# A change to a kernel

A Trainium2 kernel in raw Bass. Each change is traced through the code before it is run; then its result is given, and at the end why.

## The inputs

From the reference program:

~~~python
kernel_name = 'mk_flamingo_gated_d1_seqx_r8_a0ae12'
~~~

The reference program's inputs, by name, type and shape:

~~~text
x: float32 [16, 64, 256]
ctx_2048: float32 [16, 64, 256]
g_xattn: float32 [1]
g_ffn: float32 [1]
L0_xattn_Wq: float32 [64, 64]
L0_xattn_bq: float32 [64]
L0_xattn_Wk: float32 [64, 64]
L0_xattn_bk: float32 [64]
L0_xattn_Wv: float32 [64, 64]
L0_xattn_bv: float32 [64]
L0_xattn_Wo: float32 [64, 64]
L0_xattn_bo: float32 [64]
L0_ffn_w_gating: float32 [2, 256, 1024]
L0_ffn_w_linear: float32 [1024, 256]
~~~

## The kernel

This version passes the check below. Parts that the changes do not touch are left out, as marked.

~~~python
from contextlib import ExitStack
import numpy as np
import concourse.bass as bass
from concourse import mybir
ALU = mybir.AluOpType
ACT = mybir.ActivationFunctionType
AX = mybir.AxisListType
F32 = mybir.dt.float32
BF16 = mybir.dt.bfloat16
I32 = mybir.dt.int32
I16 = mybir.dt.int16
B, CH, T = 16, 64, 256
H, D = 8, 8
HID = 1024
P = 128
TILES = B // 2
UNITS = 2 * H
KC = T // P
EPS = 1e-5
SCORE_SCALE = 1.0 / float(np.sqrt(np.float32(D)))
Q_TERMS = (0, 0, 0, 1, 1, 2)
K_TERMS = (0, 1, 2, 0, 1, 0)
# ... lines 23 to 28 stand in the diff
E4M3_MAGIC = 1.5 * 2.0 ** 20
E4M3_MIN_NORMAL = 2.0 ** -6
# ... lines 31 to 33 left out
def rope_tables():
    theta = (1.0 / np.float32(10000.0) ** (np.arange(0, D // 2, 2, dtype=np.float32) / np.float32(D // 2)))
# ... lines 36 to 44 left out
def flamingo_layer(nc, x, ctx, g_xattn, g_ffn, w_heads, b_heads, wo_bv, w_gating, w_linear, cos_sin, ident, out):
# ... lines 46 to 48 left out
    parts_dram = nc.dram_tensor("parts_dram", (2, 2, P, TERMS, T), BF16, kind="Internal").ap()
    max_dram = nc.dram_tensor("max_dram", (2, 2, 2, UNITS, P), BF16, kind="Internal").ap()
    with ExitStack() as stack:
        def sb(name, shape, dt):
            return stack.enter_context(nc.sbuf_tensor(name, shape, dt))
        def sem(name):
            return stack.enter_context(nc.semaphore(name))
        x_sb = sb("x_sb", [P, TILES * T], F32)
# ... lines 57 to 60 left out
        w_out = sb("w_out", [P, CH + 1], F32)
        w_o, bv_sb = w_out[:, 0:CH], w_out[:, CH:CH + 1]
        rope_sb = sb("rope_sb", [P, 2, T], F32)
        ident_f = sb("ident_f", [P, P], F32)
        ident_b = sb("ident_b", [P, P], BF16)
        b_proj = sb("b_proj", [P, 5], F32)
        gates = sb("gates", [P, 2], F32)
# ... lines 68 to 73 stand in the diff
        norm1 = [sb(f"norm1_{n}", [P, TILES], F32) for n in range(4)]
        stats2 = sb("stats2", [P, 6], F32)
        moments2 = sb("moments2", [P, 2], F32)
        norm2 = [sb(f"norm2_{n}", [P, 1], F32) for n in range(4)]
# ... lines 78 to 83 left out
        parts = sb("parts", [P, 3, 2 * T], BF16)
        q_exp = [sb(f"q_exp{p}", [P, UNITS * T], BF16) for p in range(2)]
# ... lines 86 to 95 stand in the diff
        xn2_pow = sb("xn2_pow", [P, T], F32)
        xn2_sum = sb("xn2_sum", [P, T], F32)
        xn_b = sb("xn_b", [P, TILES * T], BF16)
        xn_t = sb("xn_t", [P, 2, KC, HALF], BF16)
        w_stage = sb("w_stage", [P, 2 * HID], F32)
        w_pow = sb("w_pow", [P, 2 * HID], F32)
        w_sum = sb("w_sum", [P, 2 * HID], F32)
# ... lines 103 to 114 stand in the diff
        max_ps = [bank(f"max_ps{n}") for n in range(2)]
        pv_ps = [bank(f"pv_ps{n}") for n in range(2)]
# ... lines 117 to 123 stand in the diff
        x_loaded = sem("x_loaded")
        w_loaded = sem("w_loaded")
        consts_loaded = sem("consts_loaded")
        g_loaded = sem("g_loaded")
        wts_loaded = sem("wts_loaded")
        wts_pow = sem("wts_pow")
        wts_sum = sem("wts_sum")
        wts_ready = sem("wts_ready")
        zeroed_v = sem("zeroed_v")
        zeroed_p = sem("zeroed_p")
        gates_ready = sem("gates_ready")
# ... lines 135 to 143 left out
        v_ready = sem("v_ready")
# ... lines 145 to 152 left out
        expanded = [sem(f"expanded{s}") for s in range(2)]
# ... lines 154 to 159 stand in the diff
        scores_done = sem("scores_done")
        exp_done = sem("exp_done")
        pv_done = sem("pv_done")
        ot_ready = sem("ot_ready")
        inv_ready = sem("inv_ready")
        scaled = sem("scaled")
        onorm_ready = sem("onorm_ready")
        wo_done = sem("wo_done")
        y_ready = sem("y_ready")
        x1_ready = sem("x1_ready")
        ln2 = sem("ln2")
        xn2_ready = sem("xn2_ready")
# ... lines 172 to 175 left out
        up_done = sem("up_done")
        gelu_ready = sem("gelu_ready")
        act_ready = sem("act_ready")
        act8_ready = sem("act8_ready")
        down_done = sem("down_done")
        ffnb_ready = sem("ffnb_ready")
        out_ready = sem("out_ready")
        out_stored = sem("out_stored")
        W_DMAS = 5
        CONST_DMAS = 5
# ... lines 186 to 192 stand in the diff
            eng.wait_ge(s, count)
        def cols(i, n):
            return bass.ds(i * n, n)
# ... lines 196 to 205 left out
        def is_step(k, *steps):
            return isinstance(k, int) and k in steps
        def rsqrt_start(eng, s, count, moments, norm):
            value, half, y, _ = norm
            eng.tensor_scalar(value, moments, EPS, None, ALU.add).then_inc(s, 1)
            eng.tensor_scalar(half, moments, EPS, -0.5, ALU.add, ALU.mult).then_inc(s, 1)
            eng.wait_ge(s, count + 1)
            eng.tensor_scalar(y.bitcast(I32), value.bitcast(I32), 1, None, ALU.logical_shift_right).then_inc(s, 1)
            eng.wait_ge(s, count + 3)
            eng.tensor_scalar(y.bitcast(I32), y.bitcast(I32), -1.0, float(0x5F3759DF), ALU.mult, ALU.add).then_inc(s, 1)
        def rsqrt_newton(eng, s, count, norm):
            _, half, y, work = norm
            eng.wait_ge(s, count)
            if y.shape[1] == 1:
                eng.scalar_tensor_tensor(work, y, y, half, ALU.mult, ALU.mult).then_inc(s, 1)
                eng.wait_ge(s, count + 1)
            else:
                eng.tensor_tensor(work, y, y, ALU.mult).then_inc(s, 1)
                eng.wait_ge(s, count + 1)
                count += 1
                eng.tensor_tensor(work, work, half, ALU.mult).then_inc(s, 1)
                eng.wait_ge(s, count + 1)
            eng.scalar_tensor_tensor(y, work, 1.5, y, ALU.add, ALU.mult).then_inc(s, 1)
        block = stack.enter_context(nc.Block())
        @block.sync
        def _(sp):
            def load_tiles(dst, src, first, last, loaded):
                for s in range(2):
                    sp.dma_start(dst[64 * s:64 * s + 64, first * T:last * T].rearrange("c (i t) -> c i t", t=T),
                                 src[s][:, first:last, :]).then_inc(loaded, 16)
            load_tiles(x_sb, x_tiles, 0, 1, x0_loaded)
# ... lines 237 to 250 stand in the diff
            def send_out(i, p):
                part_sems = (part0_ready, part1_ready, part2_ready)
                for part, (first, count) in enumerate(((0, 3), (3, 2), (5, 1))):
                    sp.wait_ge(part_sems[part], i + 1)
                    src = parts[:, part:part + 1, 0:T].broadcast_to((P, count, T))
                    sp.dma_start(parts_dram[p, 0][:, first:first + count, :], src).then_inc(parts_stored, 16)
                for first, count in ((0, 3), (3, 2), (5, 1)):
# ... lines 258 to 284 left out
            run_steps(sp, step)
            for i in range(TILES):
                sp.wait_ge(out_ready, i + 1)
                for s in range(2):
                    sp.dma_start(out_tiles[s][:, i, :], x_sb[64 * s:64 * s + 64, i * T:(i + 1) * T]).then_inc(
                        out_stored, 16)
# ... lines 291 to 296 stand in the diff
            pool.wait_ge(zeroed_p, 3)
            nc.gpsimd.memset(k_exp[1][MAX_ROW:MAX_ROW + 2, :].bitcast(F32), BF16_ONES).then_inc(zeroed_p, 1)
            def load_weights(n):
                wait(pool, wts_sum, n)
                if n < 2:
                    src = w_gating[n].rearrange("(c p) f -> p c f", p=P)
                    stage = w_stage[:].rearrange("p (c f) -> p c f", c=KC)
                else:
                    src = w_linear.rearrange("(f p) t -> p f t", p=P)
                    stage = w_stage[:].rearrange("p (f t) -> p f t", t=T)
                pool.dma_start(stage, src).then_inc(wts_loaded, 16)
            def add_weights(n):
                pool.wait_ge(wts_pow, 2 * n + 2)
                wait(pool, wts_ready, n)
                nc.gpsimd.tensor_tensor(w_sum[:], w_stage[:], w_pow[:], ALU.add).then_inc(wts_sum, 1)
            def round_weights(n):
                pool.wait_ge(wts_sum, n + 1)
                nc.gpsimd.tensor_tensor((w_gate8, w_up8, w_down8)[n][:], w_sum[:], w_pow[:],
                                        ALU.subtract).then_inc(wts_ready, 1)
            def split_parts(i):
                pool.wait_ge(qk_ready, i + 1)
                pool.wait_ge(part0_ready, i + 1)
                wait(pool, part2_ready, i)
                wait(pool, part1_ready, i)
                nc.gpsimd.tensor_tensor(left1[:], qk[:], parts[:, 0, :], ALU.subtract).then_inc(left_ready, 1)
                pool.wait_ge(left_ready, i + 1)
# ... lines 323 to 336 stand in the diff
                wait(pool, left_ready, i)
                wait(pool, part0_ready, i)
# ... lines 339 to 344 stand in the diff
                                        ALU.add).then_inc(x1_ready, 1)
            def round_second(i):
                pool.wait_ge(xn2_ready, 3 * i + 3)
                wait(pool, xnb_ready, i)
                nc.gpsimd.tensor_tensor(xn2_sum[:], xn2[:], xn2_pow[:], ALU.add).then_inc(xn2_summed, 1)
                pool.wait_ge(xn2_summed, i + 1)
                nc.gpsimd.tensor_tensor(xn_b[:, cols(i, T)], xn2_sum[:], xn2_pow[:],
                                        ALU.subtract).then_inc(xnb_ready, 1)
            load_weights(0)
            pool.wait_ge(zeroed_p, 4)
            pool.wait_ge(w_loaded, 16 * W_DMAS)
# ... lines 356 to 387 stand in the diff
            w_blocks = w_proj[:].rearrange("c (n d) -> c n d", d=P)
            for s in range(2):
                act.dma_start(w_blocks[64 * s:64 * s + 64, :, 64 * s:64 * s + 64], w_heads).then_inc(w_loaded, 16)
# ... lines 391 to 406 stand in the diff
                    gates_ready, 1)
                act.wait_ge(gates_ready, 2)
                nc.scalar.activation(gated_bo[:], out_bias[:], ACT.Copy, scale=tanh_g[:, 0:1]).then_inc(
                    gates_ready, 1)
            def take_rope(i, direct):
                src, dst = (misc_b, rope_a) if direct else (misc_a, rope_b)
# ... lines 413 to 430 left out
            def take_part1(i):
                act.wait_ge(left_ready, i + 1)
                nc.scalar.copy(parts[:, 1, :], left1[:]).then_inc(part1_ready, 1)
            def take_y(i):
                act.wait_ge(wo_done, i + 1)
                wait(act, x1_ready, i)
                if is_step(i, 0):
# ... lines 438 to 443 stand in the diff
                nc.scalar.copy(xn_t[:, first // 4, :, at], turned_rows(bank)[:, :, at]).then_inc(xt_ready, 1)
            def step(k, par, project, split, maxima, exps, finish):
                for u in range(UNITS):
                    if exps:
                        act.wait_ge(scores_done, UNITS * k + u + 1)
# ... lines 449 to 454 stand in the diff
                        take_part1(k + 2)
                    if u == 5 and is_step(k, -2):
                        take_bias()
                    if u == 6 and maxima:
# ... lines 459 to 506 stand in the diff
                    nc.vector.bn_stats(stats[:, i, :], x_sb[:, i * T:(i + 1) * T]).then_inc(ln1, 1)
                for n, i in enumerate(tiles):
                    dve.wait_ge(ln1, base + n + 1)
                    nc.vector.bn_aggr(moments[:, i, :], stats[:, i, :]).then_inc(ln1, 1)
                dve.wait_ge(ln1, base + 2 * count)
                norm = [n[:, first:first + count] for n in norm1]
# ... lines 513 to 516 left out
                base += 2 * count + 4 + steps * NEWTON_STEPS
                dve.wait_ge(ln1, base)
                for i in tiles:
                    nc.vector.tensor_scalar(xn_sb[:, i * T:(i + 1) * T], x_sb[:, i * T:(i + 1) * T],
                                            moments[:, i, 0:1], norm1[2][:, i:i + 1], ALU.subtract,
                                            ALU.mult).then_inc(xn_ready, 1)
# ... lines 523 to 528 stand in the diff
                nc.vector.memset(v_ext[p][:], 0.0).then_inc(zeroed_v, 1)
            dve.wait_ge(zeroed_v, 6)
            for p in range(2):
                pairs = v_ext[p][:].rearrange("p (n b) r -> p n b r", b=2)
                for hl in range(2):
# ... lines 534 to 587 stand in the diff
                nc.vector.tensor_scalar(w_pow[:].bitcast(I32), w_stage[:].bitcast(I32), F32_EXPONENT, None,
                                        ALU.bitwise_and).then_inc(wts_pow, 1)
                dve.wait_ge(wts_pow, 2 * n + 1)
                nc.vector.tensor_scalar(w_pow[:], w_pow[:], E4M3_MAGIC, E4M3_MAGIC * E4M3_MIN_NORMAL, ALU.mult,
                                        ALU.max).then_inc(wts_pow, 1)
            def step(k, par, project, split, maxima, exps, finish):
                for u in range(UNITS):
                    if maxima:
                        i = k + 1
# ... lines 597 to 668 stand in the diff
            def project_bias():
                pe.wait_ge(consts_loaded, 16 * CONST_DMAS)
                pe.wait_ge(zeroed_v, 11)
                pe.wait_ge(rope_done, 4)
                for s in range(2):
                    mm = nc.tensor.matmul(misc_b[64 * s:64 * s + 64, 0:1], w_o, bv_sb, start=True, stop=True)
# ... lines 675 to 697 left out
            def scores(i, p, u):
                wait(pe, exp_done, UNITS * i + u - 1)
                at = (u // H * H + HEAD_ORDER[u % H]) * T
                for c in range(KC):
                    mm = nc.tensor.matmul(exp_ps[u % 2][:, c * T:(c + 1) * T], k_exp[p][:, at + c * P:at + (c + 1) * P],
                                          q_exp[p][:, at:at + T], start=True, stop=True)
                mm.then_inc(scores_done, 1)
            def weigh(i, p, n):
                s, hl = n // 2, n % 2
# ... lines 707 to 727 stand in the diff
                mm.then_inc(wo_done, 1)
            def turn_rows(bank, first, count):
                pe.wait_ge(xnb_ready, first + count)
                for c in range(KC):
                    for i in range(first, first + count):
                        mm = nc.tensor.transpose(turned_rows(bank)[:, c, i % 4 * P:(i % 4 + 1) * P],
                                                 xn_b[:, i * T + c * P:i * T + (c + 1) * P], ident_b[:])
                mm.then_inc(xt_done, 1)
            def step(k, par, project, split, maxima, exps, finish):
                def capped(i, by):
                    return by * (min(i, TILES - 1) + 1) if isinstance(i, int) else by * (i + 1)
                if is_step(k, -2):
                    project_bias()
                for u in range(UNITS):
                    if maxima:
                        if u % H == 0:
                            pe.wait_ge(expanded[u // H], EXPANDED * (k + 2))
                        maximum_scores(k + 1, 1 - par, u)
                    if exps:
                        if u % H == 0:
                            pe.wait_ge(max_loaded[u // H], 16 * (k + 1))
# ... lines 749 to 794 stand in the diff
            pe.wait_ge(wts_ready, 2)
            pe.wait_ge(xt_ready, 1)
# ... lines 797 to 824 stand in the diff
    from concourse.bass_utils import run_bass_kernel_spmd
# ... lines 826 to 831 left out
    heads = (L0_xattn_Wq, np.asarray(L0_xattn_Wq)[partner], L0_xattn_Wk, np.asarray(L0_xattn_Wk)[partner], L0_xattn_Wv)
# ... lines 833 to 848 left out
~~~

## The check

Each version is built for the chip and then run in the instruction-level simulator with its race detector on. The run must end, and the outputs must be finite and agree with the reference within bounds. A version can fail by a data race, a semaphore race, a deadlock, NaN or inf, wrong values, a read of memory that it has not written, or a refusal by the build. The simulator fills memory that was never written with NaN and refuses most reads of bytes that still belong to an earlier tile. The race detector takes semaphore waits and drains, with what follows from them, as order. Queue order serves between TensorE's matmuls and transposes, except in the row-tile case below; on another engine it does not order a compute instruction's write after an earlier compute instruction's read, whatever the distance. It also counts as data races, when nothing orders them, two engines on one PSUM bank and 32-partition quadrant, reads included; two matmuls from different row tiles of one tiling mode into one bank and quadrant; and two Pool instructions in which different Q7 cores both read or both write the same 16 partitions, the cores being counted from each operand's start partition. A wait on an engine's compute instruction covers its earlier compute instructions. Most reads of SBUF or PSUM bytes last written under another tensor's name are refused, padding included.

## Change 1, to the kernel above

~~~diff
--- before.py
+++ after.py
@@ -23,6 +23,7 @@
 TERMS = len(Q_TERMS)
 MAX_ROW = 64
 F_CH = HID // P
+PAIRS = F_CH // 2
 ROWS = TILES * P
 HALF = ROWS // 2
 HEAD_ORDER = (0, 2, 4, 6, 1, 3, 5, 7)
@@ -68,6 +69,7 @@
         tanh_g = sb("tanh_g", [P, 2], F32)
         out_bias = sb("out_bias", [P, 1], F32)
         gated_bo = sb("gated_bo", [P, 1], F32)
+        one_and_half = sb("one_and_half", [P, 1], F32)
         zero_rows = sb("zero_rows", [2, H * T], BF16)
         stats = sb("stats", [P, TILES, 6], F32)
         moments = sb("moments", [P, TILES, 2], F32)
@@ -86,10 +88,11 @@
         k_exp = [sb(f"k_exp{p}", [P, UNITS * T], BF16) for p in range(2)]
         v_ext = [sb(f"v_ext{p}", [P, KC * 2 * H, 32], F32) for p in range(2)]
         max_cols = sb("max_cols", [P, 2, UNITS], F32)
-        max_rows = sb("max_rows", [UNITS, 2, 2, P], BF16)
+        max_parts = sb("max_parts", [P, 2, 2, UNITS], BF16)
+        max_rows = sb("max_rows", [2 * UNITS, 2, P], BF16)
         probs = sb("probs", [P, 8, KC * T], F32)
         o_t = sb("o_t", [P, 2, T], F32)
-        inv_sum = sb("inv_sum", [P, 2, 16], F32)
+        inv_sum = sb("inv_sum", [P, 2 * T // 32, 2], F32)
         o_norm = sb("o_norm", [P, 2, T], F32)
         attn_y = sb("attn_y", [P, T], F32)
         xn2 = sb("xn2", [P, T], F32)
@@ -103,12 +106,13 @@
         w_gate8 = sb("w_gate8", [P, KC * HID], BF16)
         w_up8 = sb("w_up8", [P, KC * HID], BF16)
         w_down8 = sb("w_down8", [P, F_CH * T], BF16)
-        gelu_b = sb("gelu_b", [P, 2, HALF], BF16)
-        act_b = sb("act_b", [P, 2, HALF], BF16)
-        act_pow = sb("act_pow", [P, 2, HALF], BF16)
-        act_sum = sb("act_sum", [P, 2, HALF], F32)
-        act8 = sb("act8", [P, F_CH * ROWS], BF16)
-        ffn_b = sb("ffn_b", [P, TILES // 2, T], BF16)
+        pairs_a = w_stage[:].bitcast(BF16).rearrange("p (m n r) -> p m n r", m=2, n=2)
+        pairs_b = w_pow[:].bitcast(BF16).rearrange("p (m n r) -> p m n r", m=2, n=2)
+        gelu_b, up_b = pairs_a[:, 0], pairs_a[:, 1]
+        act_b, act_pow = pairs_b[:, 0], pairs_b[:, 1]
+        act_sum = w_sum[:].rearrange("p (n r) -> p n r", n=2)
+        act8 = sb("act8", [P, 2 * F_CH * HALF], BF16)
+        ffn_b = sb("ffn_b", [P, TILES * T], BF16)
         def bank(name):
             return stack.enter_context(nc.psum_tensor(name, [P, 512], F32))
         exp_ps = [bank(f"exp_ps{n}") for n in range(2)]
@@ -117,7 +121,10 @@
         misc_a = bank("misc_a")
         misc_b = bank("misc_b")
         ffn_ps = (max_ps, exp_ps)
+        turned_max = misc_a[0:2 * UNITS, 0:P // 2].bitcast(BF16)
         last_ps = (pv_ps[1], misc_b, exp_ps[0], exp_ps[1])
+        def pair(buffer, slot):
+            return buffer[:, slot]
         def turned_rows(bank):
             return bank[:].bitcast(BF16).rearrange("p (c r) -> p c r", c=KC)
         x0_loaded = sem("x0_loaded")
@@ -154,6 +161,7 @@
         max_done = sem("max_done")
         reduced = sem("reduced")
         maxt_done = sem("maxt_done")
+        maxpart_ready = sem("maxpart_ready")
         maxrow_ready = sem("maxrow_ready")
         max_stored = [sem(f"max_stored{s}") for s in range(2)]
         max_loaded = [sem(f"max_loaded{s}") for s in range(2)]
@@ -186,7 +194,7 @@
         PARTS_STORED = 6 * 16
         EXPANDED = 3 * 16
         NEWTON_STEPS = 3
-        LN_STEPS = 6 + 2 * NEWTON_STEPS
+        LN_STEPS = 6 + 4 * NEWTON_STEPS
         def wait(eng, s, count):
             if isinstance(count, int) and count <= 0:
                 return
@@ -237,14 +245,20 @@
             load_tiles(ctx_sb, ctx_tiles, 0, 1, ctx0_loaded)
             load_tiles(x_sb, x_tiles, 1, TILES, x_loaded)
             load_tiles(ctx_sb, ctx_tiles, 1, TILES, ctx_loaded)
+            for n, g in enumerate((g_xattn, g_ffn)):
+                sp.dma_start(gates[:, n:n + 1], g.broadcast_to((P, 1))).then_inc(g_loaded, 16)
+            sp.wait_ge(zeroed_v, 2)
+            for g in range(4):
+                sp.dma_start(w_out[32 * g:32 * g + 16, :], wo_bv[16 * g:16 * g + 16, :]).then_inc(consts_loaded, 16)
+            sp.dma_start(ident_f[:], ident).then_inc(consts_loaded, 16)
             def fetch_ctx(i, p):
                 wait(sp, v_done, i - 1)
                 for s in range(2):
                     src = ctx_tiles[s][:, bass.ds(i, 1), :].rearrange("c i t -> c (i t)")
                     sp.dma_start(ctx_v[p][64 * s:64 * s + 64, :], src).then_inc(ctx_v_loaded[p], 16)
             def max_trip(i, p, s):
-                sp.wait_ge(maxrow_ready, 4 * i + 2 * s + 2)
-                sp.dma_start(max_dram[p, s].rearrange("j u q -> u j q"), max_rows[:, s]).then_inc(max_stored[s], 16)
+                sp.wait_ge(maxrow_ready, 2 * i + s + 1)
+                sp.dma_start(max_dram[p, s].rearrange("j u q -> (j u) q"), max_rows[:, s]).then_inc(max_stored[s], 16)
                 sp.wait_ge(max_stored[s], 16 * (i + 1))
                 sp.dma_start(q_exp[p][MAX_ROW:MAX_ROW + 2, s * H * T:(s + 1) * H * T],
                              max_dram[p, s].rearrange("j u q -> j (u q)")).then_inc(max_loaded[s], 16)
@@ -291,6 +305,7 @@
             sp.wait_ge(out_stored, 16 * 2 * TILES)
         @block.gpsimd
         def _(pool):
+            nc.gpsimd.memset(one_and_half[:], 1.5)
             nc.gpsimd.memset(zero_rows[:], 0.0).then_inc(zeroed_p, 1)
             nc.gpsimd.memset(q_exp[1][:].bitcast(F32), 0.0).then_inc(zeroed_p, 1)
             nc.gpsimd.memset(k_exp[1][:].bitcast(F32), 0.0).then_inc(zeroed_p, 1)
@@ -323,14 +338,15 @@
                 pool.wait_ge(part1_ready, i + 1)
                 nc.gpsimd.tensor_tensor(parts[:, 2, :], left1[:], parts[:, 1, :],
                                         ALU.subtract).then_inc(part2_ready, 1)
-            def rotate(i):
-                def of_both(t):
-                    return t.rearrange("p (n t) -> p n t", n=2)
-                table = [rope_sb[:, n:n + 1, :].broadcast_to((P, 2, T)) for n in range(2)]
+            def of_both(t):
+                return t.rearrange("p (n t) -> p n t", n=2)
+            table = [rope_sb[:, n:n + 1, :].broadcast_to((P, 2, T)) for n in range(2)]
+            def rotate_by_cos(i):
                 pool.wait_ge(rope_done, 4 * i + 2)
                 wait(pool, qk_ready, i)
                 nc.gpsimd.tensor_tensor(of_both(by_cos[:]), of_both(rope_a[:]), table[0],
                                         ALU.mult).then_inc(cos_done, 1)
+            def rotate_by_sin(i):
                 pool.wait_ge(rope_done, 4 * i + 4)
                 nc.gpsimd.tensor_tensor(of_both(by_sin[:]), of_both(rope_b[:]), table[1],
                                         ALU.mult).then_inc(sin_done, 1)
@@ -339,6 +355,19 @@
                 pool.wait_ge(cos_done, i + 1)
                 pool.wait_ge(sin_done, i + 1)
                 nc.gpsimd.tensor_tensor(qk[:], by_cos[:], by_sin[:], ALU.add).then_inc(qk_ready, 1)
+            norm2_ap = [n[:] for n in norm2]
+            def second_newton(i):
+                _, half, y, work = norm2_ap
+                for n in range(NEWTON_STEPS):
+                    base = LN_STEPS * i + 6 + 4 * n
+                    pool.wait_ge(ln2, base)
+                    nc.gpsimd.tensor_tensor(work, y, y, ALU.mult).then_inc(ln2, 1)
+                    pool.wait_ge(ln2, base + 1)
+                    nc.gpsimd.tensor_tensor(work, work, half, ALU.mult).then_inc(ln2, 1)
+                    pool.wait_ge(ln2, base + 2)
+                    nc.gpsimd.tensor_tensor(work, work, one_and_half[:], ALU.add).then_inc(ln2, 1)
+                    pool.wait_ge(ln2, base + 3)
+                    nc.gpsimd.tensor_tensor(y, work, y, ALU.mult).then_inc(ln2, 1)
             def residual(i):
                 pool.wait_ge(y_ready, i + 1)
                 nc.gpsimd.tensor_tensor(x_sb[:, cols(i, T)], x_sb[:, cols(i, T)], attn_y[:],
@@ -356,32 +385,39 @@
             def step(k, par, project, split, maxima, exps, finish):
                 if split:
                     split_parts(k + 2)
-                if is_step(k, -2, -1, 0):
-                    add_weights(k + 2)
-                    if k < 0:
-                        load_weights(k + 3)
                 if finish:
                     residual(k - 1)
-                if project:
-                    rotate(k + 3)
-                if finish:
+                    if project:
+                        rotate_by_cos(k + 3)
+                    second_newton(k - 1)
+                    if project:
+                        rotate_by_sin(k + 3)
                     round_second(k - 1)
-                if is_step(k, -2, -1, 0):
-                    round_weights(k + 2)
+                elif project:
+                    rotate_by_cos(k + 3)
+                    rotate_by_sin(k + 3)
+                for n, (add_in, round_in) in enumerate(((-2, -1), (TILES - 3, TILES - 3), (TILES - 1, TILES - 1))):
+                    if is_step(k, add_in):
+                        add_weights(n)
+                        if n < 2:
+                            load_weights(n + 1)
+                    if is_step(k, round_in):
+                        round_weights(n)
             run_steps(pool, step)
             residual(TILES - 1)
-            def round_hidden(j, f, half, slot):
-                pool.wait_ge(act_ready, 4 * j + 4)
-                at = bass.ds(f * ROWS + half * HALF, HALF)
-                nc.gpsimd.tensor_tensor(act8[:, at], act_sum[:, slot, :], act_pow[:, slot, :],
-                                        ALU.subtract).then_inc(act8_ready, 1)
-            for f in range(F_CH):
-                round_hidden(f, f, 0, f % 2)
-                if f == 3:
+            def round_hidden(m, slot):
+                pool.wait_ge(act_ready, 4 * m + 4)
+                nc.gpsimd.tensor_tensor(act8[:, bass.ds(m * 2 * HALF, 2 * HALF)], pair(act_sum, slot),
+                                        pair(act_pow, slot), ALU.subtract).then_inc(act8_ready, 1)
+            for m in range(PAIRS):
+                if m == 0:
+                    second_newton(TILES - 1)
+                if m == 1:
                     round_second(TILES - 1)
-            with pool.Fori(0, F_CH // 2, 1) as t:
-                for n in range(2):
-                    round_hidden(F_CH + 2 * t + n, 2 * t + n, 1, n)
+                round_hidden(m, m % 2)
+            with pool.Fori(PAIRS, 2 * PAIRS - 1, 2) as m:
+                round_hidden(m, 0)
+                round_hidden(m + 1, 1)
         @block.scalar
         def _(act):
             act.wait_ge(zeroed_v, 1)
@@ -391,16 +427,10 @@
             for s in range(2):
                 act.dma_start(b_proj[64 * s:64 * s + 64, :], b_heads).then_inc(w_loaded, 16)
             act.dma_start(rope_sb[:], cos_sin).then_inc(w_loaded, 16)
-            for n, g in enumerate((g_xattn, g_ffn)):
-                act.dma_start(gates[:, n:n + 1], g.broadcast_to((P, 1))).then_inc(g_loaded, 16)
-            act.wait_ge(zeroed_v, 2)
-            for g in range(4):
-                act.dma_start(w_out[32 * g:32 * g + 16, :], wo_bv[16 * g:16 * g + 16, :]).then_inc(consts_loaded, 16)
-            act.dma_start(ident_f[:], ident).then_inc(consts_loaded, 16)
-            act.wait_ge(g_loaded, 32)
-            nc.scalar.activation(tanh_g[:], gates[:], ACT.Tanh).then_inc(gates_ready, 1)
             act.wait_ge(w_loaded, 16 * W_DMAS)
             def take_bias():
+                act.wait_ge(g_loaded, 32)
+                nc.scalar.activation(tanh_g[:], gates[:], ACT.Tanh).then_inc(gates_ready, 1)
                 act.wait_ge(gates_ready, 1)
                 act.wait_ge(bias_done, 1)
                 nc.scalar.activation(out_bias[:], misc_b[:, 0:1], ACT.Identity, bias=b_proj[:, 4:5]).then_inc(
@@ -438,6 +468,10 @@
                     act.wait_ge(gates_ready, 3)
                 nc.scalar.activation(attn_y[:], misc_a[:, 0:T], ACT.Identity, bias=gated_bo[:],
                                      scale=tanh_g[:, 0:1]).then_inc(y_ready, 1)
+            def take_max(i, s):
+                act.wait_ge(maxt_done, 2 * i + s + 1)
+                wait(act, max_stored[s], 16 * i)
+                nc.scalar.copy(max_rows[:, s], turned_max).then_inc(maxrow_ready, 1)
             def take_turned(n, bank, first, count):
                 act.wait_ge(xt_done, n + 1)
                 at = slice(first % 4 * P, (first % 4 + count) * P)
@@ -449,6 +483,8 @@
                         wait(act, pv_done, 4 * k + u // 4 - 1)
                         nc.scalar.activation(probs[:, u % 8, :], exp_ps[u % 2][:], ACT.Exp,
                                              scale=SCORE_SCALE).then_inc(exp_done, 1)
+                    if u == 2 and exps:
+                        take_max(k, 1)
                     if u == 1 and split:
                         take_part0(k + 2)
                     if u == 4 and split:
@@ -459,48 +495,45 @@
                         take_v(k + 1, 1 - par)
                     if u == 7 and finish:
                         take_y(k - 1)
-                    if u == 11 and project:
+                    if u == 9 and project:
                         take_rope(k + 3, True)
+                    if u == 10 and maxima:
+                        take_max(k + 1, 0)
                     if u == 13 and project:
                         take_rope(k + 3, False)
                     if u == 12 and is_step(k, TILES - 2):
                         take_turned(0, misc_b, 0, 4)
             run_steps(act, step)
-            def gelu(j, slot):
+            def gelu(j, slot, chunk):
                 act.wait_ge(up_done, j + 1)
-                nc.scalar.activation(gelu_b[:, slot, :], ffn_ps[slot][0][:],
-                                     ACT.Gelu_apprx_tanh).then_inc(gelu_ready, 1)
-            def take_down(i, bank, slot):
+                at = slice(chunk * HALF, (chunk + 1) * HALF)
+                nc.scalar.activation(gelu_b[:, slot, at], ffn_ps[chunk][0][:], ACT.Gelu_apprx_tanh).then_inc(
+                    gelu_ready, 1)
+                nc.scalar.copy(up_b[:, slot, at], ffn_ps[chunk][1][:]).then_inc(gelu_ready, 1)
+            def take_down(i, bank):
                 act.wait_ge(down_done, i + 1)
-                nc.scalar.copy(ffn_b[:, slot, :], bank[:, 0:T]).then_inc(ffnb_ready, 1)
-            for f in range(F_CH):
-                gelu(f, f % 2)
-                if f == 1:
+                nc.scalar.copy(ffn_b[:, cols(i, T)], bank[:, 0:T]).then_inc(ffnb_ready, 1)
+            def gelu_pair(m, slot):
+                wait(act, act_ready, 4 * (m - 2) + 1)
+                for chunk in range(2):
+                    gelu(2 * m + chunk, slot, chunk)
+            for m in range(PAIRS):
+                gelu_pair(m, m % 2)
+                if m == 0:
                     take_y(TILES - 1)
-                if f == 3:
+                if m == 1:
                     take_turned(1, misc_b, TILES // 2, TILES // 2 - 1)
             take_turned(2, misc_a, TILES - 1, 1)
-            def second_half(t, first):
-                for n in range(2):
-                    gelu(F_CH + 2 * t + n, n)
-                if not first:
-                    act.wait_ge(out_ready, t)
-                take_down(t, pv_ps[0], 0)
-            second_half(0, True)
-            with act.Fori(1, F_CH // 2, 1) as t:
-                second_half(t, False)
+            with act.Fori(PAIRS, 2 * PAIRS - 1, 2) as m:
+                for slot in range(2):
+                    gelu_pair(m + slot, slot)
+                    take_down(m + slot - PAIRS, pv_ps[0])
             for n in range(TILES // 2):
-                if n == 0:
-                    act.wait_ge(out_ready, TILES // 2)
-                take_down(TILES // 2 + n, last_ps[n], n)
+                take_down(TILES // 2 + n, last_ps[n])
         @block.vector
         def _(dve):
             nc.vector.memset(w_proj[:], 0.0).then_inc(zeroed_v, 1)
             nc.vector.memset(w_out[:], 0.0).then_inc(zeroed_v, 1)
-            nc.vector.memset(q_exp[0][:].bitcast(F32), 0.0)
-            nc.vector.memset(k_exp[0][:].bitcast(F32), 0.0).then_inc(zeroed_v, 1)
-            dve.wait_ge(zeroed_v, 3)
-            nc.vector.memset(k_exp[0][MAX_ROW:MAX_ROW + 2, :].bitcast(F32), BF16_ONES).then_inc(zeroed_v, 1)
             def first_norm(first, count, base):
                 tiles = range(first, first + count)
                 for i in tiles:
@@ -523,6 +556,10 @@
                 return base
             dve.wait_ge(x0_loaded, 32)
             first_steps = first_norm(0, 1, 0)
+            nc.vector.memset(q_exp[0][:].bitcast(F32), 0.0)
+            nc.vector.memset(k_exp[0][:].bitcast(F32), 0.0).then_inc(zeroed_v, 1)
+            dve.wait_ge(zeroed_v, 3)
+            nc.vector.memset(k_exp[0][MAX_ROW:MAX_ROW + 2, :].bitcast(F32), BF16_ONES).then_inc(zeroed_v, 1)
             dve.wait_ge(x_loaded, 32)
             first_norm(1, TILES - 1, first_steps)
             for p in range(2):
@@ -534,54 +571,56 @@
                     nc.vector.memset(pairs[:, :, hl, 16 + hl], 1.0).then_inc(zeroed_v, 1)
             dve.wait_ge(consts_loaded, 16 * CONST_DMAS)
             nc.vector.tensor_copy(ident_b[:], ident_f[:]).then_inc(zeroed_v, 1)
-            def max_row(i, s):
-                src = (misc_b if s == 0 else misc_a)[0:UNITS, 0:P]
-                dve.wait_ge(maxt_done, 2 * i + s + 1)
-                wait(dve, max_stored[s], 16 * i)
-                nc.vector.tensor_scalar(max_rows[:, s, 0, :], src, -1.0, None, ALU.mult).then_inc(maxrow_ready, 1)
-                dve.wait_ge(maxrow_ready, 4 * i + 2 * s + 1)
-                nc.vector.scalar_tensor_tensor(max_rows[:, s, 1, :], src, -1.0, max_rows[:, s, 0, :], ALU.mult,
-                                               ALU.subtract).then_inc(maxrow_ready, 1)
-            def divide_start(i, s):
-                dve.wait_ge(pv_done, 4 * i + 2 * s + 2)
-                nc.vector.transpose(o_t[:, s, :], pv_ps[s][:, 0:T]).then_inc(ot_ready, 1)
-                dve.wait_ge(ot_ready, 2 * i + s + 1)
-                blocks = o_t[:, s, :].rearrange("p (n r) -> p n r", r=32)
-                nc.vector.reciprocal(inv_sum[:, s, :].rearrange("p (n b) -> p n b", b=2),
-                                     blocks[:, :, 16:18]).then_inc(inv_ready, 1)
-            def divide_end(i, s):
-                dve.wait_ge(inv_ready, 2 * i + s + 1)
-                heads = o_t[:, s, :].rearrange("p (n r) -> p n r", r=32)[:, :, 0:16].rearrange(
-                    "p n (b d) -> p n b d", b=2)
-                inv = inv_sum[:, s, :].rearrange("p (n b o) -> p n b o", b=2, o=1).broadcast_to((P, T // 32, 2, D))
-                nc.vector.tensor_tensor(heads, heads, inv, ALU.mult).then_inc(scaled, 1)
-                dve.wait_ge(scaled, 2 * i + s + 1)
-                wait(dve, wo_done, i)
-                nc.vector.transpose(o_norm[:, s, :], o_t[:, s, :]).then_inc(onorm_ready, 1)
-            norm2_ap = [n[:] for n in norm2]
+            def max_high(i, s):
+                dve.wait_ge(reduced, UNITS * i + H * (s + 1))
+                wait(dve, maxt_done, 2 * (i - 1) + s + 1)
+                nc.vector.tensor_scalar(max_parts[:, s, 0, :], max_cols[:, s, :], -1.0, None,
+                                        ALU.mult).then_inc(maxpart_ready, 1)
+            def max_low(i, s):
+                dve.wait_ge(maxpart_ready, 4 * i + 2 * s + 1)
+                nc.vector.scalar_tensor_tensor(max_parts[:, s, 1, :], max_cols[:, s, :], -1.0, max_parts[:, s, 0, :],
+                                               ALU.mult, ALU.subtract).then_inc(maxpart_ready, 1)
+            blocks = o_t[:].rearrange("p s t -> p (s t)").rearrange("p (n r) -> p n r", r=32)
+            def divide(i, p, part):
+                if part == 0:
+                    dve.wait_ge(pv_done, 4 * (i + 1))
+                    nc.vector.transpose(o_t[:].rearrange("p s t -> p (s t)"), pv_ps[p][:]).then_inc(ot_ready, 1)
+                if part == 1:
+                    dve.wait_ge(ot_ready, i + 1)
+                    nc.vector.reciprocal(inv_sum[:], blocks[:, :, 16:18]).then_inc(inv_ready, 1)
+                if part == 2:
+                    dve.wait_ge(inv_ready, i + 1)
+                    heads = blocks[:, :, 0:16].rearrange("p n (b d) -> p n b d", b=2)
+                    inv = inv_sum[:].rearrange("p n (b o) -> p n b o", o=1).broadcast_to((P, 2 * T // 32, 2, D))
+                    nc.vector.tensor_tensor(heads, heads, inv, ALU.mult).then_inc(scaled, 1)
+                if part == 3:
+                    dve.wait_ge(scaled, i + 1)
+                    wait(dve, wo_done, i)
+                    nc.vector.transpose(o_norm[:].rearrange("p s t -> p (s t)"),
+                                        o_t[:].rearrange("p s t -> p (s t)")).then_inc(onorm_ready, 1)
             def second_stats(i):
                 dve.wait_ge(x1_ready, i + 1)
                 nc.vector.bn_stats(stats2[:], x_sb[:, cols(i, T)]).then_inc(ln2, 1)
+            def second_moments(i):
                 dve.wait_ge(ln2, LN_STEPS * i + 1)
                 nc.vector.memset(norm2[3][:], 0.0)
                 nc.vector.bn_aggr(moments2[:], stats2[:]).then_inc(ln2, 1)
             def second_guess(i):
                 dve.wait_ge(ln2, LN_STEPS * i + 2)
-                rsqrt_start(dve, ln2, LN_STEPS * i + 2, moments2[:, 1:2], norm2_ap)
-            def second_newton(i, n):
-                rsqrt_newton(dve, ln2, LN_STEPS * i + 6 + 2 * n, norm2_ap)
+                rsqrt_start(dve, ln2, LN_STEPS * i + 2, moments2[:, 1:2], [n[:] for n in norm2])
             def second_apply(i):
                 dve.wait_ge(ln2, LN_STEPS * (i + 1))
                 wait(dve, xnb_ready, i)
                 nc.vector.tensor_scalar(xn2[:], x_sb[:, cols(i, T)], moments2[:, 0:1], norm2[2][:], ALU.subtract,
                                         ALU.mult).then_inc(xn2_ready, 1)
-            def second_powers(i):
-                dve.wait_ge(xn2_ready, 3 * i + 1)
-                nc.vector.tensor_scalar(xn2_pow[:].bitcast(I32), xn2[:].bitcast(I32), F32_EXPONENT, None,
-                                        ALU.bitwise_and).then_inc(xn2_ready, 1)
-                dve.wait_ge(xn2_ready, 3 * i + 2)
-                nc.vector.tensor_scalar(xn2_pow[:], xn2_pow[:], E4M3_MAGIC, E4M3_MAGIC * E4M3_MIN_NORMAL, ALU.mult,
-                                        ALU.max).then_inc(xn2_ready, 1)
+            def second_powers(i, part):
+                dve.wait_ge(xn2_ready, 3 * i + 1 + part)
+                if part == 0:
+                    nc.vector.tensor_scalar(xn2_pow[:].bitcast(I32), xn2[:].bitcast(I32), F32_EXPONENT, None,
+                                            ALU.bitwise_and).then_inc(xn2_ready, 1)
+                else:
+                    nc.vector.tensor_scalar(xn2_pow[:], xn2_pow[:], E4M3_MAGIC, E4M3_MAGIC * E4M3_MIN_NORMAL,
+                                            ALU.mult, ALU.max).then_inc(xn2_ready, 1)
             def weight_powers(n):
                 dve.wait_ge(wts_loaded, 16 * (n + 1))
                 wait(dve, wts_ready, n)
@@ -597,72 +636,72 @@
                         s, h = u // H, u % H
                         dve.wait_ge(max_done, UNITS * i + u + 1)
                         if h == 0:
-                            wait(dve, maxt_done, 2 * (i - 1) + s + 1)
+                            wait(dve, maxpart_ready, 4 * (i - 1) + 2 * s + 2)
                         nc.vector.tensor_reduce(max_cols[:, s, 2 * h:2 * h + 2],
                                                 max_ps[u % 2][:].rearrange("p (c t) -> p c t", c=KC),
                                                 AX.X, ALU.max).then_inc(reduced, 1)
-                    if u == 1 and exps:
-                        max_row(k, 1)
-                    if u == 2 and finish:
-                        divide_start(k - 1, 1)
-                    if u == 3 and finish:
-                        divide_end(k - 1, 1)
+                    if u == 0 and exps:
+                        max_low(k, 1)
+                    if u in (2, 3, 4, 5) and finish:
+                        divide(k - 1, 1 - par, u - 2)
+                    if u == 8 and maxima:
+                        max_high(k + 1, 0)
                     if u == 9 and maxima:
-                        max_row(k + 1, 0)
-                    if u == 10 and exps:
-                        divide_start(k, 0)
-                    if u == 11 and exps:
-                        divide_end(k, 0)
+                        max_low(k + 1, 0)
                     if u == 9 and finish:
                         second_stats(k - 1)
                     if u == 10 and finish:
+                        second_moments(k - 1)
+                    if u == 11 and finish:
                         second_guess(k - 1)
-                    if u == 12 and finish:
-                        second_newton(k - 1, 0)
-                        second_newton(k - 1, 1)
-                    if u == 13 and finish:
-                        second_newton(k - 1, 2)
+                    if u == 14 and finish:
                         second_apply(k - 1)
-                    if u == 14 and finish:
-                        second_powers(k - 1)
-                if is_step(k, -3, -2, -1):
-                    weight_powers(k + 3)
+                    if u == 15 and finish:
+                        second_powers(k - 1, 0)
+                    if u == 15 and maxima:
+                        max_high(k + 1, 1)
+                    if u == 15 and finish:
+                        second_powers(k - 1, 1)
+                    if u == 4 and is_step(k, TILES - 1):
+                        weight_powers(2)
+                if is_step(k, -3, 0):
+                    weight_powers(k // 3 + 1)
             run_steps(dve, step)
-            divide_start(TILES - 1, 1)
-            divide_end(TILES - 1, 1)
-            def hidden(j, slot):
-                dve.wait_ge(gelu_ready, j + 1)
-                nc.vector.tensor_tensor(act_b[:, slot, :], gelu_b[:, slot, :], ffn_ps[slot][1][:],
-                                        ALU.mult).then_inc(act_ready, 1)
-                dve.wait_ge(act_ready, 4 * j + 1)
-                wait(dve, act8_ready, j - 1)
-                nc.vector.tensor_scalar(act_pow[:, slot, :].bitcast(I16), act_b[:, slot, :].bitcast(I16),
-                                        BF16_EXPONENT, None, ALU.bitwise_and).then_inc(act_ready, 1)
-                dve.wait_ge(act_ready, 4 * j + 2)
-                nc.vector.tensor_scalar(act_pow[:, slot, :], act_pow[:, slot, :], E4M3_MAGIC,
-                                        E4M3_MAGIC * E4M3_MIN_NORMAL, ALU.mult, ALU.max).then_inc(act_ready, 1)
-                dve.wait_ge(act_ready, 4 * j + 3)
-                nc.vector.tensor_tensor(act_sum[:, slot, :], act_b[:, slot, :], act_pow[:, slot, :],
-                                        ALU.add).then_inc(act_ready, 1)
-            def output(i, slot):
+            for part in range(4):
+                divide(TILES - 1, 1, part)
+            def hidden(m, slot):
+                product, power = pair(act_b, slot), pair(act_pow, slot)
+                dve.wait_ge(gelu_ready, 4 * m + 4)
+                nc.vector.tensor_tensor(product, pair(gelu_b, slot), pair(up_b, slot), ALU.mult).then_inc(act_ready, 1)
+                dve.wait_ge(act_ready, 4 * m + 1)
+                wait(dve, act8_ready, m - 1)
+                nc.vector.tensor_scalar(power.bitcast(I16), product.bitcast(I16), BF16_EXPONENT, None,
+                                        ALU.bitwise_and).then_inc(act_ready, 1)
+                dve.wait_ge(act_ready, 4 * m + 2)
+                nc.vector.tensor_scalar(power, power, E4M3_MAGIC, E4M3_MAGIC * E4M3_MIN_NORMAL, ALU.mult,
+                                        ALU.max).then_inc(act_ready, 1)
+                dve.wait_ge(act_ready, 4 * m + 3)
+                nc.vector.tensor_tensor(pair(act_sum, slot), product, power, ALU.add).then_inc(act_ready, 1)
+            def output(i):
                 dve.wait_ge(ffnb_ready, i + 1)
-                nc.vector.scalar_tensor_tensor(x_sb[:, cols(i, T)], ffn_b[:, slot, :], tanh_g[:, 1:2],
+                nc.vector.scalar_tensor_tensor(x_sb[:, cols(i, T)], ffn_b[:, cols(i, T)], tanh_g[:, 1:2],
                                                x_sb[:, cols(i, T)], ALU.mult, ALU.add).then_inc(out_ready, 1)
-            for f in range(F_CH):
-                hidden(f, f % 2)
-                if f == 2:
+            for m in range(PAIRS):
+                hidden(m, m % 2)
+                if m == 0:
                     second_stats(TILES - 1)
+                    second_moments(TILES - 1)
                     second_guess(TILES - 1)
-                    for n in range(NEWTON_STEPS):
-                        second_newton(TILES - 1, n)
+                if m == 1:
                     second_apply(TILES - 1)
-                    second_powers(TILES - 1)
-            with dve.Fori(0, F_CH // 2, 1) as t:
-                for n in range(2):
-                    hidden(F_CH + 2 * t + n, n)
-                output(t, 0)
+                    second_powers(TILES - 1, 0)
+                    second_powers(TILES - 1, 1)
+            with dve.Fori(PAIRS, 2 * PAIRS - 1, 2) as m:
+                for slot in range(2):
+                    hidden(m + slot, slot)
+                    output(m + slot - PAIRS)
             for n in range(TILES // 2):
-                output(TILES // 2 + n, n)
+                output(TILES // 2 + n)
         @block.tensor
         def _(pe):
             pe.wait_ge(w_loaded, 16 * W_DMAS)
@@ -707,21 +746,20 @@
                 pe.wait_ge(exp_done, UNITS * i + 4 * n + 4)
                 if n == 0:
                     pe.wait_ge(v_ready, 2 * (i + 1))
-                if hl == 0:
-                    wait(pe, ot_ready, 2 * (i - 1) + s + 1)
+                    wait(pe, ot_ready, i - 1)
                 for c in range(KC):
                     for g in range(4):
-                        mm = nc.tensor.matmul(pv_ps[s][32 * g:32 * g + 32, 0:T],
+                        mm = nc.tensor.matmul(pv_ps[p][32 * g:32 * g + 32, s * T:(s + 1) * T],
                                               v_ext[p][:, (c * 2 + s) * H + 2 * g + hl, :],
                                               probs[:, (4 * n + g) % 8, c * T:(c + 1) * T],
                                               start=(hl == 0 and c == 0), stop=(hl == 1 and c == KC - 1))
                 mm.then_inc(pv_done, 1)
             def turn_maxima(i, s):
-                pe.wait_ge(reduced, UNITS * i + H * (s + 1))
-                nc.tensor.transpose((misc_b if s == 0 else misc_a)[0:UNITS, 0:P], max_cols[:, s, :],
-                                    ident_f[:]).then_inc(maxt_done, 1)
+                pe.wait_ge(maxpart_ready, 4 * i + 2 * s + 2)
+                nc.tensor.transpose(turned_max, max_parts[:, s].rearrange("p j u -> p (j u)"),
+                                    ident_b[:]).then_inc(maxt_done, 1)
             def out_projection(i):
-                pe.wait_ge(onorm_ready, 2 * (i + 1))
+                pe.wait_ge(onorm_ready, i + 1)
                 for s in range(2):
                     mm = nc.tensor.matmul(misc_a[64 * s:64 * s + 64, 0:T], w_o, o_norm[:, s, :], start=True,
                                           stop=True)
@@ -749,46 +787,46 @@
                         scores(k, par, u)
                     if u == 1 and finish:
                         weigh(k - 1, 1 - par, 3)
-                    if u == 1 and exps:
+                    if u == 2 and exps:
                         wait(pe, rope_done, capped(k + 2, 4))
+                        wait(pe, maxrow_ready, 2 * k + 1)
                         wait(pe, y_ready, k - 1)
                         turn_maxima(k, 1)
                     if u == 3 and maxima:
                         wait(pe, rope_done, capped(k + 2, 4))
-                        wait(pe, maxrow_ready, 4 * k + 2)
                         project_v(k + 1, 1 - par)
-                    if u == 6 and finish:
-                        wait(pe, maxrow_ready, capped(k, 4))
+                    if u == 7 and finish:
+                        wait(pe, maxrow_ready, capped(k, 2))
                         out_projection(k - 1)
-                    if u == 8 and maxima:
-                        wait(pe, v_ready, 2 * (k + 2))
-                        turn_maxima(k + 1, 0)
-                    if u == 10 and project:
+                    if u == 8 and project:
                         if is_step(k, -2):
                             pe.wait_ge(gates_ready, 2)
-                        wait(pe, maxrow_ready, 4 * (k + 1) + 2)
+                        wait(pe, v_ready, 2 * (k + 2))
                         project_half(k + 3, True)
+                    if u == 10 and maxima:
+                        wait(pe, y_ready, k)
+                        wait(pe, maxrow_ready, 2 * (k + 1))
+                        turn_maxima(k + 1, 0)
                     if u == 12 and project:
                         wait(pe, rope_done, 4 * (k + 3))
-                        wait(pe, maxrow_ready, 4 * (k + 1))
-                        wait(pe, y_ready, k)
+                        wait(pe, maxrow_ready, 2 * (k + 1) + 1)
                         project_half(k + 3, False)
                     if u == 10 and is_step(k, TILES - 2):
-                        pe.wait_ge(maxrow_ready, 4 * (k + 1) + 2)
+                        pe.wait_ge(v_ready, 2 * TILES)
                         turn_rows(misc_b, 0, 4)
                     if u in (5, 9, 13) and exps:
                         weigh(k, par, (u - 5) // 4)
             run_steps(pe, step)
             def gate_and_up(j, f, half, slot):
-                wait(pe, act_ready, 4 * (j - 2) + 1)
+                wait(pe, gelu_ready, 2 * (j - 1))
                 for w, dst in zip((w_gate8, w_up8), ffn_ps[slot]):
                     for c in range(KC):
                         mm = nc.tensor.matmul(dst[:], w[:, bass.ds(f * P + c * HID, P)], xn_t[:, half, c, :],
                                               start=(c == 0), stop=(c == KC - 1))
                 mm.then_inc(up_done, 1)
-            def down(i, bank):
+            def down(at, bank):
                 for f in range(F_CH):
-                    mm = nc.tensor.matmul(bank[:, 0:T], act8[:, bass.ds(i * P + f * ROWS, P)],
+                    mm = nc.tensor.matmul(bank[:, 0:T], act8[:, bass.ds(at + f * HALF, P)],
                                           w_down8[:, f * T:(f + 1) * T], start=(f == 0), stop=(f == F_CH - 1))
                 mm.then_inc(down_done, 1)
             weigh(TILES - 1, 1, 3)
@@ -797,28 +835,28 @@
             for f in range(F_CH):
                 gate_and_up(f, f, 0, f % 2)
                 if f == 1:
-                    pe.wait_ge(maxrow_ready, 4 * TILES)
+                    pe.wait_ge(maxrow_ready, 2 * TILES)
                     out_projection(TILES - 1)
                 if f == 3:
                     turn_rows(misc_b, TILES // 2, TILES // 2 - 1)
             pe.wait_ge(y_ready, TILES)
             turn_rows(misc_a, TILES - 1, 1)
             pe.wait_ge(xt_ready, 3)
-            def second_half(t, first):
+            def second_half(m, first):
                 for n in range(2):
-                    gate_and_up(F_CH + 2 * t + n, 2 * t + n, 1, n)
+                    gate_and_up(2 * m + n, 2 * (m - PAIRS) + n, 1, n)
                 if first:
                     pe.wait_ge(wts_ready, 3)
-                    pe.wait_ge(act8_ready, F_CH)
+                    pe.wait_ge(act8_ready, PAIRS)
                 else:
-                    pe.wait_ge(ffnb_ready, t)
-                down(t, pv_ps[0])
-            second_half(0, True)
-            with pe.Fori(1, F_CH // 2, 1) as t:
-                second_half(t, False)
-            pe.wait_ge(act8_ready, 2 * F_CH)
+                    pe.wait_ge(ffnb_ready, m - PAIRS)
+                down((m - PAIRS) * P, pv_ps[0])
+            second_half(PAIRS, True)
+            with pe.Fori(PAIRS + 1, 2 * PAIRS, 1) as m:
+                second_half(m, False)
+            pe.wait_ge(act8_ready, 2 * PAIRS)
             for n in range(TILES // 2):
-                down(TILES // 2 + n, last_ps[n])
+                down(F_CH * HALF + n * P, last_ps[n])
 def kernel(x, ctx_2048, g_xattn, g_ffn, L0_xattn_Wq, L0_xattn_bq, L0_xattn_Wk, L0_xattn_bk, L0_xattn_Wv, L0_xattn_bv,
            L0_xattn_Wo, L0_xattn_bo, L0_ffn_w_gating, L0_ffn_w_linear):
     import concourse.bacc as bacc
~~~

### Trace

1. The diff, hunk by hunk.
- Adds `PAIRS` = 4.
- Adds `one_and_half`.
- `max_parts` and bf16 `max_rows` are reshaped, `inv_sum` too.
- `gelu_b`, `up_b` become views of `w_stage`; `act_b`, `act_pow` of `w_pow`; `act_sum` of `w_sum`. `ffn_b` widens.
- `turned_max` is a bf16 view of `misc_a`.
- New semaphore `maxpart_ready`; `LN_STEPS` 12 becomes 18.
- Gate and constant loads move from ACT to SP; `max_trip` counts change.
- Pool: second Newton moves here, weight rounding is spread to k = -2, -1, 5, 7, and hidden rounding goes by pairs.
- ACT: tanh moves, `take_max` is new, GELU goes by pairs with an `up_b` copy.
- DVE: memsets move, maxima split, `divide` covers a whole bank, powers split.
- PE: `pv_ps[p]`, `turn_maxima`, waits in the step and the FFN.

2. Shapes of the views. `w_stage` is 2048 fp32 = 4096 bf16 = m 2 × n 2 × r 1024, and 2·HALF = 1024, so `gelu_b[:, slot, at]` with 512 columns fits. `act_sum` is 2 × 1024 fp32. `act8` is 2·8·512 = 8192, as before; `down` at `f * HALF` matches the pair order. Each view keeps its parent's tensor, so no name changes. Removed buffers outweigh the growth of `ffn_b`.

3. Second Newton. Does the count add up? Stats 1, aggregate 2, four from `rsqrt_start` make 6, and 3·4 on Pool make 18 = `LN_STEPS`. `pool.wait_ge(ln2, base)` covers the DVE memset of `norm2[3]`, which precedes the aggregate. `one_and_half` is written before four incrementing Pool memsets, and `pool.wait_ge(zeroed_p, 4)` follows. First norm keeps its own 2-per-step form.

4. Maxima. For tile 0, s = 0: `max_high` waits `reduced` 8, `max_low` waits `maxpart_ready` 1, `turn_maxima` waits 2. s = 1 gives 3 and 4. `maxt_done` and `maxrow_ready` run 2i+s+1. The bf16 transpose writes 128 bf16 in 256 bytes on 32 partitions; the Trainium skill's PSUM page says a transpose writes the input dtype uncast and that unit-step, even runs starting on a 4-byte boundary land in place. ACT reads bf16 from PSUM, also allowed. `max_rows` has 32 partitions, j then u, matching `"j u q -> (j u) q"`.

5. `misc_a` reuse. At step k, u 2, PE waits `rope_done`, `maxrow_ready` 2k+1 and `y_ready` k-1; at u 7, `maxrow_ready` 2k+2; at u 10, `y_ready` k; at u 12, `maxrow_ready` 2k+3. From k = 1 on, those cover the ACT reads before each write, and ACT's calls at u 2, 7, 10 come in the same order. No cycle appears.

6. `pv_ps`. `weigh(i)` fills `pv_ps[p]`, s in columns 0 or 256. The s = 1 start clears bits of s = 0, whose groups are already complete, so no sum is lost. n = 0 waits `ot_ready` i-1, which is tile i-2's transpose, the bank's last reader. `o_t` rewritten by tile i: `pv_done` 4(i+1) comes from PE after `out_projection(i-1)` waited `onorm_ready` i, so the earlier reads are ordered.

7. FFN counts. `gate_and_up` j waits `gelu_ready` 2(j-1): two per chunk, so chunk j-2 is evacuated. `hidden(m)` waits 4m+4. `gelu_pair(m)` waits `act_ready` 4(m-2)+1, the last product from that slot. The `Fori(4, 7, 2)` loops visit 4 and 6. `act_pow` and `act_sum` wait `act8_ready` m-1. Steady state closes.

8. First trips through the aliased bytes need care: who used `w_stage`, `w_pow` and `w_sum` last? Weight 2: Pool at k = 5 does `add_weights(1)`, `load_weights(2)` and `round_weights(1)`; DVE at k = 7, u 4 does `weight_powers(2)`; Pool at k = 7 does `residual(6)`, `second_newton(6)`, `round_second(6)`, then `add_weights(2)` and `round_weights(2)`. `round_second(6)` waits `xn2_ready` 21, which DVE gives at u 15 of k = 7. So the Pool read of all of `w_stage` comes at the very end of the steps.

9. Does ACT wait for that read before writing `gelu_b`? `gelu_pair(0, 0)` has `wait(act, act_ready, -7)`, which returns at once; then `act.wait_ge(up_done, 1)`. PE reaches that after `weigh(TILES - 1, 1, 3)`, `pe.wait_ge(wts_ready, 2)` and `pe.wait_ge(xt_ready, 1)`. `wts_ready` 2 is `round_weights(1)`, from k = 5; `xt_ready` 1 concerns tiles 0 to 3. `gate_and_up(0)` waits `gelu_ready` -2, skipped. `wts_ready` 3 is waited only in `second_half(PAIRS, True)`.

10. Could another wait carry it? At k = 7 ACT's `take_y(6)` needs `x1_ready` 6; even 7, from `residual(6)`, precedes `add_weights(2)` in Pool's order. `take_y(7)`, which waits 7, comes after `gelu_pair(0)` anyway. DVE's `second_apply(6)` needs `ln2` from `second_newton(6)`, also earlier. Pool's `residual(7)` comes after the rounding, but its `x1_ready` 8 is first awaited by `second_stats(7)`, after `hidden(0)`. PE's `xnb_ready` 7 is awaited only after f = 3. So nothing after `round_second(6)` on Pool reaches ACT. The DVE read of `w_stage` is covered: `onorm_ready` from u 5 follows u 4, and PE waits it. The Pool read is not.

11. Bytes: gelu(0) chunk 0 writes bf16 0..511 of `w_stage`, the first 1024 bytes per partition; `add_weights(2)` reads 8192 from byte 0. They overlap with no order, ACT write against Pool read.

12. Same question for `w_pow` and `w_sum`. `hidden(0, 0)` waits `gelu_ready` 4 only, then writes `act_b` into `w_pow`; its `act8_ready` wait is for -1, skipped. `add_weights(2)` and `round_weights(2)` read `w_pow`; `w_sum` is read too, while `act_sum` overwrites it. Also unordered. The older separate buffers had no such overlap.

13. Moved start-up. `zeroed_v` still counts w_proj 1, w_out 2, k_exp 3 and 4; SP waits 2 before `w_out`, and its x loads are issued earlier, so DVE's `x0_loaded` is met. `gates` load and tanh are ordered by `g_loaded` 32. The body of `run_steps` is left out; k = 5 as an integer step is not visible, and no fault is drawn from that.

14. Weighing: counts, shapes and PSUM waits close, and no deadlock shows. The missing order between weight 2's Pool reads and the first GELU and product writes does not depend on timing, since no semaphore chain joins them. The race detector is expected to report it; wrong down weights would be a later consequence. The forecast is a data race on `w_stage`, with `w_pow` and `w_sum` behind it.

Verdict before the run: it fails with a data race (chance of passing: 5 in 100).

### Result

The version failed with a data race.

~~~text
RaceCondition: Single-core race (core 0)
WRITE(w_stage) without proper synchronization with prior op READ(w_stage) which is Pool instruction #163, but this WRITE is only synchronized with Pool instructions through #145.
Prior Instruction I-737 :  PL TensorTensor wait:S[wts_ready]>=2 out=[dt.float32@w_sum_set:[[2048, 128], [1, 2048]]] in=[dt.float32@w_stage_set:[[2048, 128], [1, 2048]], dt.float32@w_pow_set:[[2048, 128], [1, 2048]]] op=AluOpType.add  update:S[wts_sum]++1
Current Instruction I-1399 : ACT Activation wait:S[up_done]>=1 out=[dt.bfloat16@w_stage_set:[[4096, 128], [1, 512]]] in=[dt.float32@max_ps0_set:[[512, 128], [1, 512]], 0, 1, 0] func=ActivationFunctionType.Gelu_apprx_tanh  update:S[gelu_ready]++1
~~~

## Trying a fix

Steps 8 to 12 found this fault. I-737, Pool #163, is `add_weights(2)`; I-1399 is the first GELU, ordered only through Pool #145. Waiting on ACT for `wts_ready` 3 covers both Pool readers; `gelu_ready` 4 carries that order to `hidden(0)` for `w_pow` and `w_sum`.

~~~diff
--- before.py
+++ after.py
@@ -518,4 +518,5 @@
                 for chunk in range(2):
                     gelu(2 * m + chunk, slot, chunk)
+            act.wait_ge(wts_ready, 3)
             for m in range(PAIRS):
                 gelu_pair(m, m % 2)
~~~

The third `wts_ready` increment comes from `round_weights(2)`, so every old read of the three aliased buffers precedes the first GELU. Pool reaches it before `residual(TILES - 1)`, needing only work of the steps, so no cycle through `take_y(TILES - 1)` arises. No count or space changes. The remaining risk is a second fault in the FFN that the race hid; the recounted `act_ready`, `act8_ready` and `gelu_ready` waits close. Chance of passing: 88 in 100.

The patched version passed the check.

The run confirms that waiting on `wts_ready` 3 ahead of the first GELU closes the race and brings no deadlock or wrong values; the patched version was not run on a chip. It cures the fault and keeps the shared memory and the late weight schedule. It gives up any overlap of the first GELU with weight 2's rounding. PE's `pe.wait_ge(wts_ready, 2)` raised to 3 is another place, which would hold back the first matmuls too; it was not run.

## Why change 1 failed

The rule is the check's own: two engines' accesses to the same SBUF bytes, at least one of them a write, need a chain of semaphore waits or drains.

The first kernel kept `gelu_b`, `act_b`, `act_pow` and `act_sum` in their own buffers and did weight 2 at k = 0, so no late Pool read met these writes. A chip is exposed too: the Trainium skill's architecture page calls unsynced concurrent access a real hazard, and a GELU landing before the read would corrupt `w_down8`. No chip run shows it.

The trace in hindsight. Steps 8 to 11 decided it: Pool's last read of `w_stage`, the waits ahead of the first GELU, and the overlapping bytes. Step 3 is false in "First norm keeps its own 2-per-step form": the call with `TILES - 1` has a seven-column `y`, so `rsqrt_newton` takes its else branch with three increments; only the one-tile call has two. The `w_pow` and `w_sum` overlaps of step 12 follow from the code, but were not run to a message; in the patched version the same wait orders them through `gelu_ready`. Step 13 left `run_steps` open; the printed `S[wts_ready]>=2` on the Pool add confirms that weight 2's add was issued. Step 1 is false in saying that `max_parts` is reshaped: the diff adds it, and of the three named there `max_rows` and `inv_sum` change shape. The passing run bears out steps 2 to 7, that sentence of step 3 aside, for the simulator only; the patched version keeps the views of step 2.

To carry over. When a staging buffer is reused for a later phase and its last use is also moved later, list the last reader and the last writer on every engine and find the wait or drain by which the first new writer is ordered after each. A first-trip wait with a count of zero or less orders nothing.
